# A change to a kernel

A Trainium2 kernel in raw Bass. Each change is traced through the code before it is run; then its result is given, and at the end why.

## The inputs

From the reference program:

~~~python
kernel_name = 'mk_conv_seq_d4_conv_nhwc384_r4_611aa4'
~~~

The reference program's inputs, by name, type and shape:

~~~text
x: float32 [4, 32, 32, 96]
L0_conv_sin: float32 [32, 32, 8]
L0_conv_cos: float32 [32, 32, 8]
L0_conv_mask: float32 [12, 1024, 1024]
L0_conv_pos_w: float32 [3, 3, 1, 96]
L0_conv_pos_b: float32 [96]
L0_conv_ln1_g: float32 [96]
L0_conv_ln1_b: float32 [96]
L0_conv_q_w: float32 [96, 96]
L0_conv_q_b: float32 [96]
L0_conv_k_w: float32 [96, 96]
L0_conv_k_b: float32 [96]
L0_conv_v_w: float32 [96, 96]
L0_conv_v_b: float32 [96]
L0_conv_lepe_w: float32 [5, 5, 1, 96]
L0_conv_lepe_b: float32 [96]
L0_conv_out_w: float32 [96, 96]
L0_conv_out_b: float32 [96]
L0_conv_ln2_g: float32 [96]
L0_conv_ln2_b: float32 [96]
L0_conv_fc1_w: float32 [96, 384]
L0_conv_fc1_b: float32 [384]
L0_conv_fc2_w: float32 [384, 96]
L0_conv_fc2_b: float32 [96]
L0_conv_dw_w: float32 [3, 3, 1, 384]
L0_conv_dw_b: float32 [384]
L1_conv_ln_g: float32 [96]
L1_conv_ln_b: float32 [96]
L1_conv_w_in: float32 [384, 96]
L1_conv_w_out: float32 [96, 192]
L1_conv_f_wih_fw: float32 [288, 192]
L1_conv_f_whh_fw: float32 [288, 96]
L1_conv_f_bih_fw: float32 [288]
L1_conv_f_bhh_fw: float32 [288]
L1_conv_f_wih_rv: float32 [288, 192]
L1_conv_f_whh_rv: float32 [288, 96]
L1_conv_f_bih_rv: float32 [288]
L1_conv_f_bhh_rv: float32 [288]
L1_conv_b_wih_fw: float32 [288, 192]
L1_conv_b_whh_fw: float32 [288, 96]
L1_conv_b_bih_fw: float32 [288]
L1_conv_b_bhh_fw: float32 [288]
L1_conv_b_wih_rv: float32 [288, 192]
L1_conv_b_whh_rv: float32 [288, 96]
L1_conv_b_bih_rv: float32 [288]
L1_conv_b_bhh_rv: float32 [288]
L2_conv_n1_g: float32 [96]
L2_conv_n1_b: float32 [96]
L2_conv_w_in: float32 [96, 192]
L2_conv_b_in: float32 [192]
L2_conv_k_conv: float32 [3, 3, 1, 192]
L2_conv_on_g: float32 [192]
L2_conv_on_b: float32 [192]
L2_conv_w_out: float32 [192, 96]
L2_conv_b_out: float32 [96]
L2_conv_n2_g: float32 [96]
L2_conv_n2_b: float32 [96]
L2_conv_w1: float32 [96, 384]
L2_conv_b1: float32 [384]
L2_conv_w2: float32 [384, 96]
L2_conv_b2: float32 [96]
L3_conv_n1_g: float32 [96]
L3_conv_n1_b: float32 [96]
L3_conv_w_in: float32 [96, 192]
L3_conv_b_in: float32 [192]
L3_conv_k_conv: float32 [3, 3, 1, 192]
L3_conv_on_g: float32 [192]
L3_conv_on_b: float32 [192]
L3_conv_w_out: float32 [192, 96]
L3_conv_b_out: float32 [96]
L3_conv_n2_g: float32 [96]
L3_conv_n2_b: float32 [96]
L3_conv_w1: float32 [96, 384]
L3_conv_b1: float32 [384]
L3_conv_w2: float32 [384, 96]
L3_conv_b2: float32 [96]
~~~

## The kernel

This version passes the check below. Parts that the changes do not touch are left out, as marked.

~~~python
import concourse.bass as bass
from concourse import mybir
from concourse.alu_op_type import AluOpType as ALU
from contextlib import ExitStack, contextmanager
F = mybir.dt.float32
BF = mybir.dt.bfloat16
H16 = mybir.dt.float16
ACT = mybir.ActivationFunctionType
AX = mybir.AxisListType
NB = 4
HH = 32
L = HH * HH
N = NB * L
C = 96
# ... lines 15 to 253 left out
ND = 4
SCANS = ('f_fw', 'b_rv', 'f_rv', 'b_fw')
NG = 3
# ... lines 257 to 259 left out
GC = 2 * NB
# ... lines 261 to 263 left out
    sb = lambda n, shape, dt=F: ctx.enter_context(nc.sbuf_tensor("g_" + n, shape, dt, side="right"))
# ... lines 265 to 267 left out
def gate_loads(nc, ctx, d, gates):
    raw = lambda n, rows: ctx.enter_context(nc.sbuf_tensor("g_" + n, [rows, ND * NG, C], F))
    gates.update(wih=[raw(f"wih{k}", GATE_ROWS[k]) for k in range(2)], whh=raw("whh", C + 1),
                 loaded=ctx.enter_context(semaphore(nc, "g_loaded")))
    return [(gates["wih"][0][:, :, :], d["L1_wih"][0:C]), (gates["wih"][1][:, :, :], d["L1_wih"][C:2 * C + 2]),
            (gates["whh"][:, :, :], d["L1_whh"]), (gates["w_in"][:, :], d["L1_w_in"]),
            (gates["w_out"][:, :, :], d["L1_w_out"].rearrange("(s p) c -> p s c", p=C))]
GATE_LOADS = 5
def down_and_gates(nc, tag, x, h, w, gates):
# ... lines 277 to 279 left out
    wi, wp, unscale, wih, whh = (gates[n] for n in ("wi", "wp", "unscale", "wih", "whh"))
    recycle(nc)
    with ExitStack() as c:
# ... lines 283 to 307 left out
        def _(act):
            act.wait_ge(gates["loaded"], 16 * GATE_LOADS)
            act.activation(magnitude, whole, ACT.Abs).then_inc(absolute, 1)
            act.wait_ge(step, 8)
            act.activation(wp[:, 0, :, 0:C], whole, ACT.Copy).then_inc(high, 1)
            for k in range(2):
                act.wait_ge(step, 9 + k)
                act.activation(wi[0:K[k], k, 0, :, 0:C], wih[k][:, :, :], ACT.Copy).then_inc(part0, 1)
            for k in range(2):
                act.wait_ge(rest0, k + 1)
                act.activation(wi[0:K[k], k, 1, :, 0:C], rests[k][:, :, :], ACT.Copy).then_inc(part1, 1)
        @block.tensor
        def _(pe):
            for b in range(NB):
                if b >= ring:
                    pe.wait_ge(taken, b - ring + 1)
                for k in range(2):
                    for s in range(FT):
                        mm = pe.matmul(product[b % ring][:, k * BANK:(k + 1) * BANK], w["w2"][:, s, :],
                                       h[s][:, b * L + k * BANK:b * L + (k + 1) * BANK], start=(s == 0),
                                       stop=(s == FT - 1))
                    if k == 1:
                        mm.then_inc(ready, 1)
                    if b == 0 and k == 0:
                        pe.wait_ge(step, 1)
                        pe.wait_ge(ident_ok, 3)
                        pe.matmul(in_row[:, 0:C + 1], row_max[:, :], ident[:, :], start=True,
                                  stop=True).then_inc(turned, 1)
                    if b == 0 and k == 1:
                        pe.wait_ge(step, 2)
                        pe.matmul(everywhere[:, 0:1], ones[:, :], largest[:, :], start=True,
                                  stop=True).then_inc(sent, 1)
        @block.vector
        def _(ve):
            def add(b):
                ve.wait_ge(ready, b + 1)
                ve.scalar_tensor_tensor(x[:, cols(b)], product[b % ring][:, :], w["b2"][:, 0:1], x[:, cols(b)],
                                        ALU.add, ALU.add).then_inc(taken, 1)
            ve.wait_ge(absolute, 1)
            ve.tensor_reduce(row_max[:, :], magnitude, AX.XY, ALU.max).then_inc(step, 1)
            ve.wait_ge(turned, 1)
            ve.tensor_reduce(largest[:, :], in_row[:, 0:C + 1], AX.X, ALU.max).then_inc(step, 1)
            ve.wait_ge(sent, 1)
            ve.tensor_scalar(power[:, :].bitcast(F), everywhere[:, 0:1], 2.0 ** -60, None,
                             ALU.max).then_inc(step, 1)
            ve.wait_ge(step, 3)
            ve.tensor_scalar(power[:, :], power[:, :], 0x7F800000, None, ALU.bitwise_and).then_inc(step, 1)
            ve.wait_ge(step, 4)
            ve.tensor_scalar(scale[:, :], power[:, :], -1.0, (254 + 14) * E23, ALU.mult,
                             ALU.add).then_inc(step, 1)
            ve.tensor_scalar(unscale[:, 0:1], power[0:C, :].bitcast(F), 2.0 ** -14, None, ALU.mult)
            ve.tensor_scalar(unscale[:, 1:2], power[0:C, :].bitcast(F), -2.0 ** -14, None,
                             ALU.mult).then_inc(step, 1)
            ve.wait_ge(step, 5)
            by = scale[:, :].bitcast(F)
            ve.tensor_scalar(negated[:, :], by, -1.0, None, ALU.mult).then_inc(step, 1)
            ve.wait_ge(step, 7)
            of_gate = lambda t: t.rearrange("p (d g) c -> p d g c", g=NG)
            keep_way, update = of_gate(whole), of_gate(whole)[:, :, 1, :]
            ve.tensor_scalar(keep_way[:, :, 0, :], keep_way[:, :, 0, :], by[0:C + 1], None, ALU.mult)
            ve.tensor_scalar(keep_way[:, :, 2, :], keep_way[:, :, 2, :], by[0:C + 1], None, ALU.mult)
            ve.tensor_scalar(update, update, negated[0:C + 1, :], None, ALU.mult).then_inc(step, 1)
            add(0)
            for k in range(2):
                of = of_gate(wih[k][:, :, :])
                for g, factor in ((0, by), (1, negated[:, :]), (2, by)):
                    op = ve.tensor_scalar(of[:, :, g, :], of[:, :, g, :], factor[0:K[k]], None, ALU.mult)
                op.then_inc(step, 1)
            add(1)
            ve.wait_ge(high, 1)
            ve.tensor_tensor(wp[:, 1, :, 0:C], whole, wp[:, 0, :, 0:C], ALU.subtract)
            for k in range(2):
                ve.wait_ge(part0, k + 1)
                ve.tensor_tensor(rests[k][:, :, :], wih[k][:, :, :], wi[0:K[k], k, 0, :, 0:C],
                                 ALU.subtract).then_inc(rest0, 1)
            add(2)
            for k in range(2):
                ve.wait_ge(part1, k + 1)
                ve.tensor_tensor(wi[0:K[k], k, 2, :, 0:C], rests[k][:, :, :], wi[0:K[k], k, 1, :, 0:C], ALU.subtract)
            add(3)
def gru_phase(nc, inner, Y, wi, wp, unscale):
    with ExitStack() as c:
        def sb(n, s, d=F): return c.enter_context(nc.sbuf_tensor("g_" + n, s, d))
# ... lines 391 to 403 stand in the diff
            pair, ("h1", "h2", "zr_mm", "n_and_gates", "pre", "n_and_zh", "h", "y"))
        block = c.enter_context(nc.Block())
        flat = lambda t: t.rearrange("p c e -> p (c e)")
        n_terms = {uk: t[:, 0:3].rearrange("p a c t -> p (a c) t").rearrange("p (c e) t -> p c e t", e=3)
                   for uk, t in n_bank.items()}
        column = lambda u, t: t if u == 0 else T - 1 - t
        def projections(pe, chunk, k, items):
            for d, g, half, i in items:
                u, K, (px, pw) = d // 2, (96, 98)[half], PRODUCTS[i]
                at = T + chunk * T if u == 0 else L - chunk * T
                o = n_terms[u, k][:, (d % 2) * NB:(d % 2 + 1) * NB, 2, :] if g == 2 else \
                    zr_bank[u, k][:, 1 - g, d % 2, :, 0:T]
                x = inner[0:K, half, px, :, bass.ds(at, T)]
                first = d % 2 == 0 and half == 0 and g != 1 and i == 0
                pe.matmul(o, wi[0:K, half, pw, d * NG + g, :], x, start=first, stop=False, skip_group_check=True)
        items = [(d, g, half, i) for d in range(ND) for g in range(NG) for half in range(2)
                 for i in range(len(PRODUCTS))]
        @block.tensor
        def _(pe):
            pe.wait_ge(init, 4)
            projections(pe, 0, 0, items)
            with pe.Fori(0, NC // UNROLL) as i:
                for kk in range(UNROLL):
                    k = kk % 2
                    for t in range(T):
                        s = (i * UNROLL + kk) * T + t
                        for u in range(2):
                            at = column(u, t)
                            for e, ok, parts in ((1, h1_ok, 2), (0, h2_ok, 1)):
                                pe.wait_ge(ok[u], s + 1)
                                for g in range(2):
                                    for d in range(2):
                                        for part in range(parts):
                                            mm = pe.matmul(zr_bank[u, k][:, 1 - g, d, :, at],
                                                           wp[0:97, part, (2 * u + d) * NG + g, :],
                                                           hp[u][0:97, d * NB:(d + 1) * NB, e], start=False,
                                                           stop=(e == 0), skip_group_check=True)
                            mm.then_inc(zr_mm[u], 1)
                            for d in range(2):
                                for part in range(2):
                                    mm = pe.matmul(n_terms[u, k][:, d * NB:(d + 1) * NB, 0:2, at],
                                                   wp[0:97, part, (2 * u + d) * NG + 2, :],
                                                   hp[u][0:97, d * NB:(d + 1) * NB, :],
                                                   start=False, stop=(part == 1), skip_group_check=True)
                            mm.then_inc(n_and_gates[u], 1)
                            q = 2 * t + u
                            projections(pe, i * UNROLL + kk + 1, 1 - k,
                                        items[q * len(items) // (2 * T):(q + 1) * len(items) // (2 * T)])
        @block.vector
        def _(ve):
            for u in range(2):
                ve.memset(gates[u][:, :, :], 0.0).then_inc(init, 1)
                ve.wait_ge(init, 2 * u + 1)
                ve.memset(gates[u][:, :, 2:3], 1.0)
                ve.memset(hp[u][0:96, :, :], 0.0)
                ve.memset(hp[u][96:97, :, 1], 1.0)
                ve.memset(hp[u][96:97, :, 0], 0.0)
                ve.memset(hs[u][:, :, :, :], 0.0).then_inc(init, 1)
            ve.wait_ge(init, 4)
            for u in range(2):
                ve.sem_inc(h1_ok[u], 1)
                ve.sem_inc(h2_ok[u], 1)
                ve.sem_inc(y_ok[u], 1)
            def before_n(u, k, t, s):
                ve.wait_ge(n_and_gates[u], 2 * s + 2)
                ve.tensor_tensor_scan(flat(tn[u][:, :, :]), flat(gates[u][:, :, 0:6:2]),
                                      flat(n_terms[u, k][0:C, :, :, column(u, t)]),
                                      0.0, ALU.mult, ALU.add).then_inc(pre[u], 1)
            def z_times_h(u, t, s):
                ve.wait_ge(y_ok[u], s + 1)
                ve.scalar_tensor_tensor(e1[u][:, :, 1], gates[u][:, :, 3], -1.0, hs[u][:, 1 - t % 2, :, 1],
                                        ALU.add, ALU.mult).then_inc(n_and_zh[u], 1)
            def new_h(u, t, s):
                ve.wait_ge(n_and_zh[u], 2 * s + 2)
                keep = flat(gates[u][:, :, 0:6:3])
                ve.tensor_tensor_scan(flat(hp[u][0:C]), keep, flat(e1[u][:, :, :]), 0.0, ALU.mult,
                                      ALU.subtract).then_inc(h1_ok[u], 1)
                ve.tensor_tensor_scan(flat(hs[u][:, t % 2]), keep, flat(e1[u][:, :, :]), 0.0, ALU.mult,
                                      ALU.subtract).then_inc(h_ok[u], 1)
            def low_part(u, t, s):
                ve.wait_ge(h_ok[u], s + 1)
                ve.tensor_tensor(hp[u][0:C, :, 0], hs[u][:, t % 2, :, 1], hp[u][0:C, :, 1],
                                 ALU.subtract).then_inc(h2_ok[u], 1)
            with ve.Fori(0, NC // UNROLL) as i:
                for kk in range(UNROLL):
                    k = kk % 2
                    for t in range(T):
                        s = (i * UNROLL + kk) * T + t
                        before_n(0, k, t, s)
                        z_times_h(0, t, s)
                        new_h(0, t, s)
                        before_n(1, k, t, s)
                        low_part(0, t, s)
                        z_times_h(1, t, s)
                        new_h(1, t, s)
                        low_part(1, t, s)
        @block.scalar
        def _(act):
            to_gate, to_tanh = act.alloc_register("g_to_gate"), act.alloc_register("g_to_tanh")
            act.reg_load(to_gate, unscale[0:1, 0:1].bitcast(mybir.dt.int32))
            act.reg_load(to_tanh, unscale[0:1, 1:2].bitcast(mybir.dt.int32))
            act.preload_act_table(ACT.Sigmoid)
            with act.Fori(0, NC // UNROLL) as i:
                for kk in range(UNROLL):
                    k = kk % 2
                    for t in range(T):
                        s = (i * UNROLL + kk) * T + t
                        for u in range(2):
                            zr = zr_bank[u, k][0:C, :, :, :, column(u, t)].rearrange("p g d b -> p g (d b)")
                            act.wait_ge(zr_mm[u], s + 1)
                            act.activation(gates[u][:, :, 3:5].rearrange("p c g -> p g c"), zr, ACT.Sigmoid,
                                           scale=to_gate).then_inc(n_and_gates[u], 1)
                            act.wait_ge(pre[u], s + 1)
                            act.activation(e1[u][:, :, 0], tn[u][:, :, 2], ACT.Tanh,
                                           scale=to_tanh).then_inc(n_and_zh[u], 1)
        @block.gpsimd
        def _(po):
            yv = Y[:, :, :].rearrange("p d (b t) -> p d b t", b=NB)
            with po.Fori(0, NC // UNROLL) as i:
                for kk in range(UNROLL):
                    k = kk % 2
                    for t in range(T):
                        s = (i * UNROLL + kk) * T + t
                        for u in range(2):
                            po.wait_ge(h_ok[u], s + 1)
                            if u:
                                po.sem_inc(seen, 1)
                            h = hs[u][:, t % 2, :, 1].rearrange("p (d b) -> p d b", d=2)
                            token = s if u == 0 else L - 1 - s
                            po.tensor_copy(yv[:, 2 * u:2 * u + 2, :, bass.ds(token, 1)],
                                           h.unsqueeze(3)).then_inc(y_ok[u], 1)
KR = 96
GROUPS_PER_HEAD = 2 * NB
CHUNKS_PER_HEAD = 4 * GROUPS_PER_HEAD
LAG = 2
BESIDE = (0, 1, 2, 3)
OTHER_TAPS = [tap for tap in range(25) if tap != 12]
def attention(nc, mask, q_rows, k_rows, v_tokens, o_parts, vpad, lepe, lepe_w):
    with ExitStack() as ctx:
        sb = lambda name, shape, dt=F: ctx.enter_context(nc.sbuf_tensor("a_" + name, shape, dt))
        sem = lambda name: ctx.enter_context(semaphore(nc, "a_" + name))
        masks = [[sb(f"mask{i}{c}", [128, L]) for c in range(4)] for i in range(2)]
        qs = [sb(f"q{i}", [KR, BANK], BF) for i in range(2)]
        ks = [sb(f"k{i}", [KR, L], BF) for i in range(2)]
        vs = [sb(f"v{i}", [128, 8, 32]) for i in range(2)]
        negated = [sb(f"negated{i}", [128, L]) for i in range(4)]
        negmax = [sb(f"negmax{i}", [128, 1]) for i in range(4)]
        probs = [sb(f"probs{i}", [128, L]) for i in range(2)]
        probs_t = [sb(f"probs_t{i}", [128, 8, BANK]) for i in range(2)]
        o_sb = [sb(f"o_sb{i}", [128, BANK]) for i in range(2)]
        ident = sb("ident", [128, 128])
        term = sb("term", [C, HH, HH])
        convolved = sem("convolved")
        scores = [ctx.enter_context(nc.psum_tensor(f"a_scores{i}", [128, L], F)) for i in range(2)]
        turned = [ctx.enter_context(nc.psum_tensor(f"a_turned{i}", [128, 4, 128], F)) for i in range(3)]
        o_ps = ctx.enter_context(nc.psum_tensor("a_o", [128, BANK], F))
        def turned_bank(half, m):
            return turned[m % 2] if half == 0 else turned[2]
        qk_in = [sem(f"qk_in{i}") for i in range(2)]
        mask_in = [sem(f"mask_in{i}") for i in range(2)]
        cleared, ident_ok = sem("cleared"), sem("ident_ok")
        v_ok, scored, maxed, expd = sem("v_ok"), sem("scored"), sem("maxed"), sem("expd")
        turned_ok = [sem(f"turned{i}") for i in range(2)]
        copied = [sem(f"copied{i}") for i in range(2)]
        max_may, v_may = sem("max_may"), sem("v_may")
        o_done, o_taken, o_out = sem("o_done"), sem("o_taken"), [sem("o_out0"), sem("o_out1")]
        block = ctx.enter_context(nc.Block())
        def heads(eng, body):
            body(0, True, False)
            with eng.Fori(1, NH - 1) as h:
                body(h, False, False)
            body(NH - 1, False, True)
        def chunk_steps():
            for m in range(CHUNKS_PER_HEAD):
                yield m, m // 4, m % 4
        @block.sync
        def _(sp):
            sp.wait_ge(cleared, 4)
            def body(h, first, last):
                for half in range(2):
                    for b in range(NB):
                        p = b % 2
                        g = h * GROUPS_PER_HEAD + half * NB + b
                        if not (first and half == 0 and b < 2):
                            sp.wait_ge(scored, 4 * (g - 1))
                        one = slice(h, h + 1) if isinstance(h, int) else bass.ds(h, 1)
                        k, q = (rows[b, one].rearrange("o r t -> (o r) t") for rows in (k_rows, q_rows))
                        sp.dma_start(ks[p][0:72, :], k).then_inc(qk_in[p], 16)
                        sp.dma_start(qs[p][0:72, :], q[:, half * BANK:(half + 1) * BANK]).then_inc(qk_in[p], 16)
                        if not (first and half == 0 and b < 3):
                            sp.wait_ge(o_taken, g - 2)
                            gb = (b - 3) % NB
                            gh = half if b == 3 else 1 - half
                            gone = one if (b == 3 or half == 1) else (slice(h - 1, h) if isinstance(h, int)
                                                                      else bass.ds(h - 1, 1))
                            for j in range(4):
                                sp.dma_start(o_parts[gone, gh, gb, j].rearrange("o r t -> (o r) t"),
# ... lines 601 to 783 left out
def bass_program(nc, d):
    RETIRED.clear()
    q_rows = nc.dram_tensor("q_rows", [NB, NH, 9 * HD, L], BF, kind="Internal").ap()
    k_rows = nc.dram_tensor("k_rows", [NB, NH, 9 * HD, L], BF, kind="Internal").ap()
    o_parts = nc.dram_tensor("o_parts", [NH, 2, NB, 4, 9, BANK], F, kind="Internal").ap()
    with ExitStack() as ctx:
        x = ctx.enter_context(nc.sbuf_tensor("x", [C, N], F))
        eps5 = ctx.enter_context(nc.sbuf_tensor("eps5", [C, 1], F))
        eps6 = ctx.enter_context(nc.sbuf_tensor("eps6", [C, 1], F))
# ... lines 793 to 812 left out
        with ExitStack() as gates_ctx:
            gates = retention_block(nc, d, x, v, vector_pairs, mean96, eps6, q_rows, k_rows, o_parts, gates_ctx)
            gru_block(nc, x, v, mean96, eps5, gates)
# ... lines 816 to 840 left out
    sb = lambda name, shape: ctx.enter_context(nc.sbuf_tensor(f"{tag}_{name}", shape, F))
# ... lines 842 to 847 left out
def feed_forward(nc, d, x, xn, w, gates):
    tag = "m0"
    recycle(nc)
    with ExitStack() as ctx:
        sb = lambda name, shape, dt=F: ctx.enter_context(nc.sbuf_tensor(f"{tag}_{name}", shape, dt))
        loads = gate_loads(nc, ctx, d, gates)
        h = [sb(f"h{f}", [128, N]) for f in range(FT)]
        with ExitStack() as c2:
            pad = [c2.enter_context(nc.sbuf_tensor(f"{tag}_pad{f}", [128, NB, HH + 2, HH + 2], F)) for f in range(FT)]
            clear(nc, tag, [strip for p in pad for strip in border(p, 1)], loads, gates["loaded"])
# ... lines 858 to 868 left out
        down_and_gates(nc, tag + "_down", x, h, w, gates)
# ... lines 870 to 872 left out
        sb = lambda name, shape, dt=F: c.enter_context(nc.sbuf_tensor("r_" + name, shape, dt))
# ... lines 874 to 972 left out
def retention_block(nc, d, x, v, vector_pairs, mean96, eps6, q_rows, k_rows, o_parts, gates_ctx):
    with ExitStack() as outer:
# ... lines 975 to 1020 left out
        gates = gate_tiles(nc, gates_ctx)
# ... lines 1022 to 1090 left out
        with ExitStack() as ctx:
# ... lines 1092 to 1098 left out
            feed_forward(nc, d, x, xn, mlp_w, gates)
    return gates
# ... lines 1101 to 1139 left out
def gru_block(nc, x, v, mean96, eps5, gates):
    with ExitStack() as outer:
        z = outer.enter_context(nc.sbuf_tensor("s_z", [C, 2, N], F))
        with ExitStack() as mid:
            y = mid.enter_context(nc.sbuf_tensor("s_y", [C, ND, N], F))
            with nc.sbuf_tensor("s_inner", [C + 2, 2, 3, NB, L + 2 * T], BF) as inner:
# ... lines 1146 to 1153 left out
                project_and_split(nc, xn, gates["w_in"], y, z, inner)
                gru_phase(nc, inner, y, gates["wi"], gates["wp"], gates["unscale"])
# ... lines 1156 to 1176 left out
        w_out = gates["w_out"]
# ... lines 1178 to 1187 left out
    sb = lambda name, shape: ctx.enter_context(nc.sbuf_tensor(f"{t_}_{name}", shape, F))
# ... lines 1189 to 1191 left out
    w.update(raw=raw, w_in=sb("w_in_g", [C, 2 * C]), w_out=sb("w_out_g", [C, 2, C + 1]), w1=sb("w1_g", [C, FFN]),
             w2=sb("w2", [128, FT, C + 1]), taps=sb("taps", [C, 2, TAPS]), in_bias=sb("in_bias", [C, 2]),
             plain=sb("plain", [C, 2]), bias=sb("bias", [C + 1, 2]), up_bias=sb("up_bias", [128, FT]))
# ... lines 1195 to 1202 left out
    sb = lambda name, shape, dt=F: ctx.enter_context(nc.sbuf_tensor("e_" + name, shape, dt))
# ... lines 1204 to 1324 left out
    bank = lambda h: slice(h * BANK, (h + 1) * BANK)
    R = C + 1
    with ExitStack() as c:
        sb = lambda name, shape, dt=F: c.enter_context(nc.sbuf_tensor("e_" + name, shape, dt))
# ... lines 1329 to 1680 left out
def kernel(**inputs):
# ... lines 1682 to 1685 left out
    a = {name: _np.asarray(value) for name, value in inputs.items()}
# ... lines 1687 to 1714 left out
    vectors = {f"{name[:2]}_{name[8:]}": value for name, value in a.items() if value.ndim == 1}
# ... lines 1716 to 1722 left out
    for name, value in t.items():
# ... lines 1724 to 1730 left out
~~~

## The check

Each version is built for the chip and then run in the instruction-level simulator with its race detector on. The run must end, and the outputs must be finite and agree with the reference within bounds. A version can fail by a data race, a semaphore race, a deadlock, NaN or inf, wrong values, a read of memory that it has not written, or a refusal by the build. The simulator fills memory that was never written with NaN and refuses most reads of bytes that still belong to an earlier tile. The race detector takes semaphore waits and drains, with what follows from them, as order. Queue order serves between TensorE's matmuls and transposes, except in the row-tile case below; on another engine it does not order a compute instruction's write after an earlier compute instruction's read, whatever the distance. It also counts as data races, when nothing orders them, two engines on one PSUM bank and 32-partition quadrant, reads included; two matmuls from different row tiles of one tiling mode into one bank and quadrant; and two Pool instructions in which different Q7 cores both read or both write the same 16 partitions, the cores being counted from each operand's start partition. A wait on an engine's compute instruction covers its earlier compute instructions. Most reads of SBUF or PSUM bytes last written under another tensor's name are refused, padding included.

## Change 1, to the kernel above

~~~diff
--- before.py
+++ after.py
@@ -391,13 +391,14 @@
         def sem(n): return c.enter_context(semaphore(nc, "g_" + n))
         hp = [sb(f"hp{u}", [97, GC, 2], H16) for u in range(2)]
         gates = [sb(f"gates{u}", [C, GC, 6]) for u in range(2)]
-        tn = [sb(f"tn{u}", [C, GC, 3]) for u in range(2)]
         e1 = [sb(f"e1{u}", [C, GC, 2]) for u in range(2)]
         hs = [sb(f"hs{u}", [C, 2, GC, 2]) for u in range(2)]
         zr_bank = {(u, k): c.enter_context(nc.psum_tensor(f"g_zr{u}{k}", [128, 2, 2, NB, 2 * T], F))
                    for u in range(2) for k in range(2)}
         n_bank = {(u, k): c.enter_context(nc.psum_tensor(f"g_n{u}{k}", [128, 4, 2 * NB, T], F))
                   for u in range(2) for k in range(2)}
+        tn = [n_bank[u, 0][0:C, 3].rearrange("p c t -> p (c t)")[:, 0:GC * 3].rearrange("p (c e) -> p c e", e=3)
+              for u in range(2)]
         init, seen = sem("init"), sem("seen")
         pair = lambda n: [sem(f"{n}{u}") for u in range(2)]
         h1_ok, h2_ok, zr_mm, n_and_gates, pre, n_and_zh, h_ok, y_ok = map(
~~~

### Trace

1. There is one hunk. It removes the SBUF tiles `tn0` and `tn1`, [C, GC, 3] with GC = 2 * NB = 8. It redefines `tn[u]` as a view of PSUM tensor `n_bank[u, 0]`: index 3 of the axis of four, flattened over 2 * NB * T, first GC * 3 = 24 columns, reshaped to [96, 8, 3]. No semaphore, wait or instruction is edited. The `tn` accessors are the scan in `before_n` (write) and the Tanh activation (read).

2. Do the bytes overlap the projection terms? `n_terms` is built from `t[:, 0:3]`, so it covers indices 0 to 2 of that axis, and index 3 was unused. The new view lies in index 3 alone, and 24 columns fit into 8 * T for any T of at least 3. No byte is shared. `first` matmuls clear written-bits over the bank and not data, so the 24 values survive them. Byte overlap is closed by `t[:, 0:3]`.

3. Are the new operands legal? The scan output is fp32 in PSUM, a 4-byte dtype, which VectorE may write. Its inputs are `gates[u]` in SBUF and `n_terms[u, k]` in PSUM: one PSUM tensor input, within the limit of one. ScalarE reads `tn[u][:, :, 2]` from PSUM, which is allowed, and Pool never touches `tn`. Each `tn` element is written by the scan before the Tanh, which has `act.wait_ge(pre[u], s + 1)`. No legality or unwritten-read fault.

4. Bank sharing remains. Each `n_bank` tensor has 4 * 8 * T fp32 per partition, at most one 2 KiB bank at T = 16 (the line that sets T is left out). The view and `n_terms[u, 0]` are thus in one bank and in the quadrants of partitions 0 to 95. The Trainium skill's PSUM page says that TensorE writing and VectorE or ScalarE accessing one bank and quadrant at once collide, disjoint columns included. So every PE write into `n_bank[u, 0]` must be ordered against every scan and Tanh of that u, whatever k is.

5. Trip kk = 0, so k = 0, t = 0, u = 0. PE writes `n_terms[0, 0]`, then `mm.then_inc(n_and_gates[0], 1)`. The Sigmoid adds the second count, and the scan waits `2 * s + 2` = 2, so it follows the matmuls. Tanh follows `pre`. The next matmuls into this bank wait `h1_ok[0]` for 2, which comes from `new_h` after `n_and_zh` reaches 2, hence after the Tanh. Projections here go to `1 - k` = 1, a different tensor. The even chunk is ordered.

6. Trip kk = 1, so k = 1. Now `projections(pe, ..., 1 - k, ...)` writes buffers with index 0, while `before_n(u, 1, t, s)` still writes `tn[u]`, which is in `n_bank[u, 0]`. Which items hit it? With P = len(PRODUCTS), `items` has 4 * 3 * 2 * P = 24P entries, d outermost. The d = 0, g = 2 items, with `o = n_terms[0, 0]...`, are indices 4P to 6P. With T = 16, slot q takes from 0.75qP to 0.75(q + 1)P: q = 6 takes 4.5P to 5.25P, wholly inside. So at t = 3, u = 0, PE issues these right after the matmul that increments `n_and_gates[0]`.

7. Does anything order that burst against the scan at t = 3? The scan waits for `n_and_gates[0]` at 2 * s + 2: one count from the last n-matmul, which precedes the burst in PE order, and one from the Sigmoid, released by `zr_mm[0]`, which is earlier still. Neither covers the burst. In the other direction, PE's latest waits for u = 0 were `h1_ok[0]` and `h2_ok[0]` at `s + 1`, which cover steps before s only. For u = 1 they are `h1_ok[1]` and `h2_ok[1]`, again about earlier steps. The scan write and the projection writes are therefore concurrent on `n_bank[0, 0]`, and the Tanh read likewise.

8. Remaining places. The d = 1, g = 2 items (10P to 12P, inside slots 13 to 15) do the same for u = 0, and d = 2 and 3 do it to `n_bank[1, 0]` in the second half of the chunk. In even chunks projections go to index 1, where no `tn` lives, so nothing is hit. Removing the SBUF tiles frees space only.

9. Forecast: the layout and operands are sound, no wait can deadlock, and values would be right if nothing collided. The second chunk, however, has TensorE filling `n_bank[0, 0]` while VectorE writes and ScalarE reads `tn[0]` in that bank and those quadrants, with no semaphore between them on any schedule. The race detector should report a PSUM bank conflict first.

Verdict before the run: it fails with a data race (chance of passing: 3 in 100).

### Result

The version failed with a data race.

~~~text
PsumBankConflict: PSUM bank conflict (core 0): PE WRITE(g_n00) and the earlier DVE WRITE(g_n00) both use PSUM bank 4, partitions 0-31, and nothing orders them: the earlier instruction is DVE instruction #1571 and engine PE is only synchronized with DVE instructions through #1570.
Prior Instruction I-10229 : DVE TensorScalarPtr wait:S[g_n_and_gates0]>=R[DVE_tmp_10226] out=[dt.float32@g_n00_set+384:[[512, 96], [1, 24]]] in=[dt.float32@g_gates0_set:[[48, 96], [2, 24]], 0, dt.float32@g_n01_set+2:[[512, 96], [16, 24]]] op0=AluOpType.mult reverse0=False op1=AluOpType.add reverse1=False apply_transpose=False is_tensor_scalar_addr=False is_scalar_tensor_tensor=True is_tensor_tensor_scan=True negate_second_output=False  update:S[g_pre0]++1
Current Instruction I-7448 :  PE Matmult out=[dt.float32@g_n00_set+32:[[512, 128], [48, 4], [1, 16]]] in=[dt.bfloat16@s_inner_set:R[PE_tmp_7298][[25344, 96], [1056, 4], [1, 16]], dt.bfloat16@g_wi_set+256:[[9216, 96], [1, 128]]] start_tensor_calc=True stop_tensor_calc=False tile_size=(128, 128) tile_position=(0, 0) 
~~~

## Trying a fix

Steps 6 and 7 found it. The PE write at `g_n00+32` is the d = 0, g = 2 projection; the DVE scan reads `g_n01+2` (t = 2) but writes `g_n00+384`. The repair must put `tn` in bank k, away from projections to `1 - k`.

~~~diff
--- before.py
+++ after.py
@@ -398,6 +398,6 @@
         n_bank = {(u, k): c.enter_context(nc.psum_tensor(f"g_n{u}{k}", [128, 4, 2 * NB, T], F))
                   for u in range(2) for k in range(2)}
-        tn = [n_bank[u, 0][0:C, 3].rearrange("p c t -> p (c t)")[:, 0:GC * 3].rearrange("p (c e) -> p c e", e=3)
-              for u in range(2)]
+        tn = {uk: t[0:C, 3].rearrange("p c t -> p (c t)")[:, 0:GC * 3].rearrange("p (c e) -> p c e", e=3)
+              for uk, t in n_bank.items()}
         init, seen = sem("init"), sem("seen")
         pair = lambda n: [sem(f"{n}{u}") for u in range(2)]
@@ -468,5 +468,5 @@
             def before_n(u, k, t, s):
                 ve.wait_ge(n_and_gates[u], 2 * s + 2)
-                ve.tensor_tensor_scan(flat(tn[u][:, :, :]), flat(gates[u][:, :, 0:6:2]),
+                ve.tensor_tensor_scan(flat(tn[u, k][:, :, :]), flat(gates[u][:, :, 0:6:2]),
                                       flat(n_terms[u, k][0:C, :, :, column(u, t)]),
                                       0.0, ALU.mult, ALU.add).then_inc(pre[u], 1)
@@ -516,5 +516,5 @@
                                            scale=to_gate).then_inc(n_and_gates[u], 1)
                             act.wait_ge(pre[u], s + 1)
-                            act.activation(e1[u][:, :, 0], tn[u][:, :, 2], ACT.Tanh,
+                            act.activation(e1[u][:, :, 0], tn[u, k][:, :, 2], ACT.Tanh,
                                            scale=to_tanh).then_inc(n_and_zh[u], 1)
         @block.gpsimd
~~~

Scan and Tanh now use `n_bank[u, k]` while projections fill `1 - k`. Recurrent matmuls into bank k wait for `h1_ok[u]`, which follows the Tanh; that wait at t = 0 also precedes the next chunk's projections for the same u into the old bank. Index 3 is unused in all four banks, and no tensor is added. The remaining risk is an even `UNROLL`, likely since k already restarts at zero every trip. Chance of passing: 93 in 100.

The patched version passed the check.

The pass confirms that scan, Tanh and projections are now ordered in each bank under the simulator; the patched version was not run on a chip. It cures the fault without an added wait. It keeps `tn` out of SBUF. Bank `k` is not the only repair, though the try says "must": the kernel with `tn` in SBUF passed too. All four banks are covered. The forecast words "an even `UNROLL`" as the remaining risk, but the risk would be an odd one; the line that sets it is left out, and the existing alternation of `k` and `1 - k` already needed an even value.

## Why change 1 failed

The rule, from the Trainium skill's PSUM page and the message, is that two engines on one bank and quadrant need an order even at disjoint columns. In the earlier passing kernel `tn` was in SBUF, so neither its scan write nor its Tanh read touched a bank that projections fill. The page reports error 1004 and mostly dropped VectorE writes when such accesses overlap, so a chip is exposed; not run.

The trace in hindsight. Step 6 decided it, finding projections with index `1 - k` = 0 entering `n_bank[0, 0]` in odd chunks, and step 7 showed that no wait orders them against the scan. The worked example, slot q = 6 at t = 3, is a real unordered pair, but the first burst is item 4P in q = 5 (3.75P to 4.5P), at t = 2, u = 1; the message reports that one, against the scan of t = 2. PE's last wait there, on `h2_ok[1]`, reaches `low_part(1, ...)` of t = 1, and the next DVE instruction is that scan. Steps 4 and 6 assumed T = 16, whose line is left out; the message's 512-element rows and 16-element steps confirm it. The Tanh reads of step 7 are not named by the message; each follows its scan through `pre`, and the same waits leave it unordered against the burst. The patched version moves them as well.

To carry over. When scratch moves into spare columns of a double-buffered PSUM bank, check which buffer index the other engine fills in each phase: a fixed index can leave the scratch in a bank and quadrant that those writes enter unordered, and disjoint columns do not help.
